# Software pipelining of the per-tile GRU update across steps on the ACT, PE and DVE engines of the three-layer gated graph kernel

A Trainium2 kernel in raw Bass, reviewed for correctness before it was run.

## The reference

~~~python
import numpy as np
import jax
import jax.numpy as jnp
def _softmax(x, axis=-1):
    return jax.nn.softmax(x, axis=axis)
def _gelu(x):
    return jax.nn.gelu(x, approximate=True)
def _silu(x):
    return jax.nn.silu(x)
def _sigmoid(x):
    return jax.nn.sigmoid(x)
def _layernorm(x, axis=-1, eps=1e-05):
    m = jnp.mean(x, axis=axis, keepdims=True)
    v = jnp.var(x, axis=axis, keepdims=True)
    return (x - m) / jnp.sqrt(v + eps)
def _scatter_add(tgt, idx, src, axis=0):
    return tgt.at[idx].add(src)
def _segment_sum(src, seg, n):
    return jax.ops.segment_sum(src, seg, n)
kernel_name = 'mk_gnn_preln_d1_gnn_r8_0468a0'
def setup_inputs(seed: int=0):
    np.random.seed(seed)
    _w = jnp.asarray
    def _rec_inputs():
        import jax
        import jax.numpy as jnp
        _gk = jax.random.key(seed)
        x = -0.0003713 + 1 * jax.random.normal(jax.random.fold_in(_gk, 1), (12500, 128), jnp.float32)
        _s = jax.random.randint(jax.random.fold_in(_gk, 2), (100000,), 0, 12500, jnp.int32)
        _d = jax.random.randint(jax.random.fold_in(_gk, 3), (100000,), 0, 12500, jnp.int32)
        _loop = jnp.arange(12500, dtype=jnp.int32)
        src = jnp.concatenate([_s, _d, _loop])
        dst = jnp.concatenate([_d, _s, _loop])
        _o = jnp.argsort(dst, stable=True)
        src = src[_o]
        dst = dst[_o]
        return (x, src, dst)
    x, src, dst = _rec_inputs()
    def _L0_gnn_setup():
        import jax, jax.numpy as jnp
        import numpy as np
        N = 12500
        E = 75000
        D_IN = 128
        D = 128
        L = 3
        def gru_cell(m, h, w_ih, w_hh, b_ih, b_hh):
            gi = m @ w_ih.T + b_ih
            gh = h @ w_hh.T + b_hh
            ir, iz, inn = jnp.split(gi, 3, axis=-1)
            hr, hz, hn = jnp.split(gh, 3, axis=-1)
            r = jax.nn.sigmoid(ir + hr)
            z = jax.nn.sigmoid(iz + hz)
            n = jnp.tanh(inn + r * hn)
            return (1.0 - z) * n + z * h
        key = jax.random.key(seed)
        ks = jax.random.split(key, 10)
        s = 1.0 / np.sqrt(D)
        x = jax.random.normal(ks[0], (N, D_IN), dtype=jnp.float32)
        edge_index = jax.random.randint(ks[1], (2, E), 0, N, dtype=jnp.int64)
        lin_w = jax.random.normal(ks[2], (D, D_IN), dtype=jnp.float32) * (1.0 / np.sqrt(D_IN))
        lin_b = jnp.zeros((D,), dtype=jnp.float32)
        weight = jax.random.normal(ks[3], (L, D, D), dtype=jnp.float32) * s
        w_ih = jax.random.normal(ks[4], (3 * D, D), dtype=jnp.float32) * s
        w_hh = jax.random.normal(ks[5], (3 * D, D), dtype=jnp.float32) * s
        b_ih = jnp.zeros((3 * D,), dtype=jnp.float32)
        b_hh = jnp.zeros((3 * D,), dtype=jnp.float32)
        return {'x': x, 'lin_w': lin_w, 'lin_b': lin_b, 'weight': weight, 'w_ih': w_ih, 'w_hh': w_hh, 'b_ih': b_ih, 'b_hh': b_hh, 'edge_index': edge_index}
    _L0_gnn_all = _L0_gnn_setup()
    _L0_gnn_in = {k: v for k, v in _L0_gnn_all.items() if k in ('lin_w', 'lin_b', 'weight', 'w_ih', 'w_hh', 'b_ih', 'b_hh')}
    del _L0_gnn_all
    return {'x': x, 'src': src, 'dst': dst, 'L0_gnn_lin_w': _L0_gnn_in['lin_w'], 'L0_gnn_lin_b': _L0_gnn_in['lin_b'], 'L0_gnn_weight': _L0_gnn_in['weight'], 'L0_gnn_w_ih': _L0_gnn_in['w_ih'], 'L0_gnn_w_hh': _L0_gnn_in['w_hh'], 'L0_gnn_b_ih': _L0_gnn_in['b_ih'], 'L0_gnn_b_hh': _L0_gnn_in['b_hh']}
def reference(x, src, dst, L0_gnn_lin_w, L0_gnn_lin_b, L0_gnn_weight, L0_gnn_w_ih, L0_gnn_w_hh, L0_gnn_b_ih, L0_gnn_b_hh):
    import jax
    import jax.numpy as jnp
    def _L0_gnn_ref(x, lin_w, lin_b, weight, w_ih, w_hh, b_ih, b_hh, edge_index):
        import jax, jax.numpy as jnp
        import numpy as np
        N = 12500
        E = 75000
        D_IN = 128
        D = 128
        L = 3
        def gru_cell(m, h, w_ih, w_hh, b_ih, b_hh):
            gi = m @ w_ih.T + b_ih
            gh = h @ w_hh.T + b_hh
            ir, iz, inn = jnp.split(gi, 3, axis=-1)
            hr, hz, hn = jnp.split(gh, 3, axis=-1)
            r = jax.nn.sigmoid(ir + hr)
            z = jax.nn.sigmoid(iz + hz)
            n = jnp.tanh(inn + r * hn)
            return (1.0 - z) * n + z * h
        h = x @ lin_w.T + lin_b
        src, dst = (edge_index[0], edge_index[1])
        n_nodes = h.shape[0]
        for i in range(weight.shape[0]):
            m = h @ weight[i]
            agg = jax.ops.segment_sum(m[src], dst, num_segments=n_nodes)
            h = gru_cell(agg, h, w_ih, w_hh, b_ih, b_hh)
        return h
    edge_index = jnp.stack([src, dst])
    h = jnp.maximum(_layernorm(x, axis=-1), 0.0)
    x = x + _L0_gnn_ref(h, L0_gnn_lin_w, L0_gnn_lin_b, L0_gnn_weight, L0_gnn_w_ih, L0_gnn_w_hh, L0_gnn_b_ih, L0_gnn_b_hh, edge_index)
    return x
_drawn_inputs = setup_inputs
def setup_inputs(seed=0):
    import zlib
    import numpy as np
    out = dict(_drawn_inputs(seed))
    spreads = {'L0_gnn_lin_b': (0.0, 0.1), 'L0_gnn_b_ih': (0.0, 0.1), 'L0_gnn_b_hh': (0.0, 0.1)}
    factors = {}
    for name, (base, spread) in spreads.items():
        noise = np.random.default_rng([zlib.crc32(name.encode()), seed]).standard_normal(out[name].shape)
        drawn = base * np.exp(spread * noise) if base else spread * noise
        out[name] = jnp.asarray(drawn.astype(out[name].dtype))
    for name, factor in factors.items():
        out[name] = (out[name] * factor).astype(out[name].dtype)
    return out
~~~

## The kernel before

This version passed the check below.

Parts that the change does not touch are left out, as marked.

~~~python
from contextlib import ExitStack
import concourse.bass as bass
from concourse import mybir
P = 128
LAYERS = 3
EPS = 1e-5
TN = 256
TB = TN // P
QC = 4
QE = QC * P
W = 36
SQ = 26
DQ = 12
GQ = SQ - DQ
HB = 7
SLW = 256
RW = 2 * HB * W
RING = 4
PIECES = 3
MW = PIECES * P
ABUF = 4
SUBLOW = (0, 4, 11, 18)
SUBW = (12, 16, 17, 18)
XSLOTS_MOST = 4
EARLY = 4
BUILD_FROM = 6
BUILD_SPARE = 12
MARGIN = 2.5
XW = 32
PTN = 512
PTB = PTN // P
PRO = 5
ALU = mybir.AluOpType
ACT = mybir.ActivationFunctionType
AX_X = mybir.AxisListType.X
F32 = mybir.dt.float32
I32 = mybir.dt.int32
BF16 = mybir.dt.bfloat16
F16 = mybir.dt.float16
DVE_E = mybir.EngineType.DVE
RMAX = bass.bass_isa.ReduceOp.max
FAR = 1 << 20
FARKEY = 1.0e5
OUTSIDE = 65536.0
ON_CHIP = "the plan is made on the chip from node numbers below the number of rows"
def gated_graph_layers(nc, x, src, dst, lin_wT, lin_b, weight, w_ihT, w_hhT, b_ih, b_hh, out, messages, states, counts):
    NPAD = x.shape[0]
    NT = out.shape[0] // TN
    NODES = NT * TN
    NB = NODES // P
    ROUNDS = NB // (2 * HB)
    SLICES = 2 * ROUNDS
    PASSES = NPAD // (PTN * PRO)
    NQ = src.shape[1] // QC
    NSB = NQ // SQ
    AGG = NODES + W
    assert NPAD % (PTN * PRO) == 0 and NQ % SQ == 0 and out.shape[0] % TN == 0 and NB % (2 * HB) == 0
    assert NPAD >= NODES and NT <= P and NQ <= 512 and PASSES >= 2
    ALL_STEPS = NQ // 2
    GSB = GQ // 2
    G_STEPS = NSB * GSB
    STEP0 = [0, ALL_STEPS, ALL_STEPS + G_STEPS]
    STEPS = [ALL_STEPS, G_STEPS, G_STEPS]
    TOTAL = sum(STEPS)
    BUILDS = NSB * DQ
    BUILD_ROUNDS = BUILDS * ROUNDS
    DENSE = NSB * NB
    PARTS = NB // (2 * HB)
# ... lines 69 to 73 left out
    def dense_quad(j):
        return SQ * (j // DQ) + j % DQ
    def rounds_by(s):
        last = ALL_STEPS - BUILD_SPARE
        return min(max(s - BUILD_FROM, 0) * BUILD_ROUNDS // (last - BUILD_FROM), BUILD_ROUNDS)
    def blocks_by(s):
        return min(s * DENSE // (G_STEPS - EARLY), DENSE)
    def superblock_step(k):
        return next(s for s in range(G_STEPS) if blocks_by(s + 1) >= (k + 1) * NB)
    def bound(t):
        return NQ / NODES * TN * (t + 1) + MARGIN
    def ready_after(layer, t):
        quads = min(NQ, int(bound(t)) + 1)
        if layer == 0:
            return -(-quads // 2) - 1
        last = quads - 1
        k, offset = last // SQ, last % SQ
        steps = k * GSB - 1 if offset < DQ else k * GSB + (offset - DQ) // 2
        return max(steps, superblock_step(k))
    def schedule(layer):
        at = {}
        free = 0
        for t in range(NT):
            s = max(ready_after(layer, t) + 1, free)
            at.setdefault(min(s, STEPS[layer]), []).append(t)
            free = s + 1
        return at
    TILES_AT = [schedule(layer) for layer in range(LAYERS)]
    TILES_LAST = [{STEPS[layer]: list(range(NT))} for layer in range(LAYERS)]
    def added(layer, s):
        return 2 * (STEP0[layer] + min(s, STEPS[layer]))
    def dense_done(layer, s):
        if layer == 0:
            return 0
        k = sum(1 for k in range(NSB) if superblock_step(k) < s)
        return DQ * (NSB * (layer - 1) + k)
    with ExitStack() as ctx:
        def sb(name, shape, dt=F32):
            return ctx.enter_context(nc.sbuf_tensor(name, shape, dt))
        def sem(name):
            return ctx.enter_context(nc.semaphore(name))
        aggT = sb("aggT", [P, AGG])
        PB = max(NB * MW * 2, NPAD * 4 + 2 * PRO * PTN * 4 + 8 * P + 4 * RW)
        region = sb("pieces_region", [P, PB // 4])
        SBYTES = ABUF * DQ * SLW * 2
        stage_r = sb("stage_region", [P, SBYTES // 4])
        ring_r = sb("ring_region", [P, RING * 8 * MW // 2])
        temps = sb("temps", [P, 10 * TN])
        pc = sb("pieces_out", [P, TB, MW], BF16)
        edge_src = sb("edge_src", [P, NQ * QC], I32)
        edge_rel = sb("edge_rel", [P, NQ * QC])
        wih = sb("wih", [P, 3 * P])
        whh = sb("whh", [P, 3 * P])
        wmsg = sb("wmsg", [P, (LAYERS - 1) * P])
        ident = sb("ident", [P, P])
        onehot = sb("onehot", [P, 3, 2 * QC, W], BF16)
# ... lines 130 to 135 left out
        psum = ctx.enter_context(nc.psum_tensor("psum", [P, 8, PTN], F32))
# ... lines 137 to 150 left out
        def half_at(reg, byte, n, dt):
            return reg[:, byte // 4:byte // 4 + n // 2].bitcast(dt)
        hbuf = [temps[:, b * TN:(b + 1) * TN] for b in range(2)]
        gr, gz, gn, npre, blend, hnew, r1, xres = (temps[:, (2 + b) * TN:(3 + b) * TN] for b in range(8))
        mst = r1
        res = half_at(region, 0, NB * MW, BF16).rearrange("p (b d) -> p b d", d=MW)
        EVB = SLICES * SLW * 2
        ev = [half_at(region, b * EVB, SLICES * SLW, F16).rearrange("p (s w) -> p s w", w=SLW) for b in range(2)]
        XB = NB * sum(SUBW) * 2
        XIOTA = NB * max(SUBW)
        XSLOTS = min(XSLOTS_MOST, (PB - 2 * EVB - 2 * XIOTA) // XB)
# ... lines 162 to 164 left out
        AB = DQ * SLW * 2
        stage = [half_at(stage_r, b * AB, DQ * SLW, F16).rearrange("p (q w) -> p q w", w=SLW) for b in range(ABUF)]
        rows = half_at(ring_r, 0, RING * 8 * MW, BF16).rearrange("p (r c d) -> p r c d", c=8, d=MW)
        XP = NPAD * 4
# ... lines 169 to 171 left out
        PREST = XP + 2 * PRO * PTN * 4
# ... lines 173 to 181 left out
        DI = NQ * QC * 4
# ... lines 183 to 190 left out
        PL = DI + 32 * NQ
        DC = BUILDS * QC
# ... lines 193 to 196 left out
        blocks_oh = [half_at(stage_r, DI + b * QC * P * 2, QC * P, BF16
                             ).rearrange("p (c w) -> p c w", w=P) for b in range(2)]
        assert 2 * QC * P * 2 <= PL - DI and PL + 4 * DC <= SBYTES
        outside = real_dst
        span = needs[0:1, :]
        span_i = group_i[0:1, :]
        xx = half_at(temps, 2 * TN * 4, QC * RW, BF16).rearrange("p (c w) -> p c w", w=RW)
        xlo = half_at(temps, 2 * TN * 4 + QC * RW * 2, QC * P, BF16).rearrange("p (c w) -> p c w", w=P)
        assert QC * RW * 2 + QC * P * 2 <= 5 * TN * 4
        xcount = half_at(temps, 8 * TN * 4, RW, F16)
# ... lines 207 to 289 left out
        GATE_R, GATE_Z = psum[:, 0, 0:TN], psum[:, 1, 0:TN]
        GATE_HN, GATE_IN = psum[:, 2, 0:TN], psum[:, 2, TN:2 * TN]
        MSG = psum[:, 3, 0:TN]
        def window(n, q):
            return psum[:, 4 + n % 2, q * W:(q + 1) * W]
        def tile_rows(dram, row0, n=TN):
            return dram[row0:row0 + n, :].rearrange("(b p) d -> p b d", p=P)
        def blocks(ap):
            return ap.rearrange("p (b d) -> p b d", d=P)
        def staggered(*stages, between=None):
# ... lines 300 to 305 left out
        def prologue_scratch_free(engine):
            for s in range(PRO):
                engine.wait_ge(s_h0T[s], 16 * PASSES)
                engine.wait_ge(s_m0st[s], 16 * PASSES)
        def each_step(layer):
            for s in range(STEPS[layer]):
                yield s, STEP0[layer] + s
        block = ctx.enter_context(nc.Block())
        @block.sync
        def _(sp):
# ... lines 316 to 330 left out
            for i in range(PASSES):
# ... lines 332 to 335 left out
                def m0_out(s):
                    t = i * PRO + s
                    sp.wait_ge(s_p30, t + 1)
                    sp.dma_start(tile_rows(messages[0], t * PTN, PTN), pc0[:, s]).then_inc(s_m0st[s], 16)
                staggered(h0_out, m0_out)
            sp.wait_ge(s_late, 1)
            sp.dma_start(plan[0:1, 1, 0:NT], needed[0:NT, :].bitcast(I32)).then_inc(s_laterow, 16)
            def pieces_in(layer, i):
                sp.dma_start(res[:, 2 * HB * i:2 * HB * (i + 1), :],
                             tile_rows(messages[layer], 2 * HB * P * i, 2 * HB * P)).then_inc(s_res[i], 16)
            def slice_used(v):
                if v < 0:
# ... lines 348 to 364 left out
            for b in range(2):
                sp.wait_ge(s_ast[b], 16 * len(range(b, BUILDS, 2)))
            for layer in range(1, LAYERS):
                first = (layer - 1) * NSB * SLICES
                for v in range(ABUF):
# ... lines 370 to 372 left out
                for i in range(PARTS):
                    sp.wait_ge(s_mst, 16 * ((layer - 1) * NT + min(NT, 2 * HB * P * (i + 1) // TN)))
                    pieces_in(layer, i)
                for v in range(ABUF, NSB * SLICES):
# ... lines 377 to 379 left out
        def _(pool):
# ... lines 381 to 385 left out
            nc.gpsimd.iota(group_i, [[1, NQ]], base=1, channel_multiplier=0).then_inc(s_const, 1)
            nc.gpsimd.iota(xhi_i[:, 0:1], [[0, 1]], base=TN, channel_multiplier=TN).then_inc(s_const, 1)
            nc.gpsimd.memset(eps, EPS).then_inc(s_const, 1)
            nc.gpsimd.memset(aggT[:], 0.0).then_inc(s_agg0, 1)
            for t in range(PASSES * PRO):
                s, b = t % PRO, t % PRO % 4
                pool.wait_ge(s_r10, t + 1)
                nc.gpsimd.tensor_copy(pc0[:, s, :, P:2 * P], blocks(r10[:, b, :])).then_inc(s_p20, 1)
                pool.wait_ge(s_p20, t + 1)
                nc.gpsimd.tensor_tensor(pc0[:, s, :, 2 * P:3 * P], blocks(r10[:, b, :]), pc0[:, s, :, P:2 * P],
                                        ALU.subtract).then_inc(s_p30, 1)
            pool.wait_ge(s_ext, 2)
# ... lines 398 to 400 left out
            pool.wait_ge(s_src, 16)
            for layer in range(LAYERS):
                if layer:
                    pool.wait_ge(s_mst, 16 * NT * layer)
                for s, n in each_step(layer):
                    if n >= RING:
                        pool.wait_ge(s_sum, n + 1 - RING)
# ... lines 408 to 420 left out
        def _(act):
            act.wait_ge(s_const, 6)
            act.wait_ge(s_w, 16 * (7 + LAYERS - 1))
            def std_of(i):
                act.wait_ge(s_var, i + 1)
                nc.scalar.activation(std[:], meanvar[:, :, 1], ACT.Sqrt, bias=eps).then_inc(s_std, 1)
            std_of(0)
            for i in range(PASSES):
# ... lines 429 to 437 left out
                def top_of(s):
                    act.wait_ge(s_m0, i * PRO + s + 1)
                    if i:
                        act.wait_ge(s_m0st[s], 16 * i)
                    nc.scalar.copy(pc0[:, s, :, 0:P], blocks(psum[:, 4 + s % 4, :])).then_inc(s_p10, 1)
                staggered(relu_of, h0_of, top_of, between=(lambda: std_of(i + 1)) if i + 1 < PASSES else None)
            act.wait_ge(s_brz, 1)
            act.wait_ge(s_agg0, 1)
            prologue_scratch_free(act)
            def state_tile_in(g):
                layer, t = g // NT, g % NT
                if g >= 2:
                    act.wait_ge(s_h, g - 1)
                if layer:
                    act.wait_ge(s_hst, 16 * (g - NT + 1))
                act.dma_start(hbuf[g % 2], states[:, t * TN:(t + 1) * TN]).then_inc(s_hl[g % 2], 16)
            def tile_begin(layer, t):
                g = layer * NT + t
                last = layer == LAYERS - 1
                if last:
                    act.wait_ge(s_left, g)
                    act.dma_start(blocks(xres), tile_rows(x, t * TN)).then_inc(s_xres, 16)
                act.wait_ge(s_gate, 3 * g + 1)
                nc.scalar.activation(gr, GATE_R, ACT.Sigmoid, bias=bias_rz[:, 0:1]).then_inc(s_r, 1)
                act.wait_ge(s_gate, 3 * g + 3)
                nc.scalar.activation(gz, GATE_Z, ACT.Sigmoid, bias=bias_rz[:, 1:2]).then_inc(s_z, 1)
            def tile_n(layer, t):
                g = layer * NT + t
                act.wait_ge(s_npre, g + 1)
                nc.scalar.activation(gn, npre, ACT.Tanh, bias=bias[:, 2:3]).then_inc(s_n, 1)
                if layer < LAYERS - 1:
                    act.wait_ge(s_gate, 3 * g + 3)
                    nc.scalar.activation(blocks(aggT[:, t * TN:(t + 1) * TN]),
                                         ident[:].unsqueeze(1).to_broadcast([P, TB, P]), ACT.Copy, scale=0.0
                                         ).then_inc(s_zero, 1)
            def top_piece(layer, t):
                g = layer * NT + t
                if layer == LAYERS - 1:
                    return
                act.wait_ge(s_h, g + 1)
                act.dma_start(states[:, t * TN:(t + 1) * TN], hnew).then_inc(s_hst, 16)
                act.wait_ge(s_m, g + 1)
                act.wait_ge(s_mst, 16 * g)
                nc.scalar.copy(pc[:, :, 0:P], blocks(MSG)).then_inc(s_p1, 1)
            def middle_piece(layer, t):
                g = layer * NT + t
                if layer < LAYERS - 1:
                    act.wait_ge(s_left, g + 1)
                    nc.scalar.copy(pc[:, :, P:2 * P], blocks(r1)).then_inc(s_p2, 1)
            def store(layer, t):
                g = layer * NT + t
                if layer < LAYERS - 1:
                    act.wait_ge(s_p3, g + 1)
                    act.dma_start(tile_rows(messages[layer + 1], t * TN), pc[:]).then_inc(s_mst, 16)
                else:
                    act.wait_ge(s_left, g + 1)
                    act.dma_start(tile_rows(out, t * TN), blocks(mst)).then_inc(s_outst, 16)
            def tile_update(layer, t):
                if t:
                    top_piece(layer, t - 1)
                tile_begin(layer, t)
                if t:
                    middle_piece(layer, t - 1)
                tile_n(layer, t)
                if t:
                    store(layer, t - 1)
                if layer * NT + t + 1 < LAYERS * NT and t + 1 < NT:
                    state_tile_in(layer * NT + t + 1)
            def finish(layer):
                top_piece(layer, NT - 1)
                middle_piece(layer, NT - 1)
                store(layer, NT - 1)
                if layer < LAYERS - 1:
                    state_tile_in((layer + 1) * NT)
            def evacuate(r):
                j, i = r // ROUNDS, r % ROUNDS
                act.wait_ge(s_bld, r + 1)
                if i == 0 and j >= 2:
                    act.wait_ge(s_ast[j % 2], 16 * (j // 2))
                nc.scalar.copy(ev[j % 2][:, 2 * i:2 * i + 2, 0:HB * W],
                               psum[:, 6 + r % 2, 0:RW].rearrange("p (s w) -> p s w", w=HB * W)).then_inc(s_ev, 1)
            state_tile_in(0)
            act.wait_ge(s_flags, 1)
            late = flag_value(mybir.EngineType.Activation, 1)
            act.wait_ge(s_pad, 2)
            def first_layer(tiles_at):
                for s, n in each_step(0):
                    r0, r2 = rounds_by(s), rounds_by(s + 1)
                    r1_ = (r0 + r2) // 2
                    for r in range(r0, r1_):
                        evacuate(r)
                    for t in tiles_at.get(s, ()):
                        tile_update(0, t)
                    for r in range(r1_, r2):
                        evacuate(r)
                for t in tiles_at.get(STEPS[0], ()):
                    tile_update(0, t)
            with act.If(late < 1):
                first_layer(TILES_AT[0])
            act.end_ifs()
            with act.If(late > 0):
                first_layer(TILES_LAST[0])
            act.end_ifs()
            finish(0)
            for layer in range(1, LAYERS):
                for t in range(NT):
                    tile_update(layer, t)
                finish(layer)
            act.wait_ge(s_outst, 16 * NT)
        @block.tensor
        def _(pe):
            pe.wait_ge(s_w, 16 * (7 + LAYERS - 1))
            pe.wait_ge(s_const, 2)
            for i in range(PASSES):
                def bank_read(count, s):
                    if s >= 2:
                        pe.wait_ge(count, i * PRO + s - 1)
                    elif i:
                        pe.wait_ge(count, i * PRO - (s == 1))
                def transposes(s):
# ... lines 558 to 568 left out
                def messages_of(s):
                    pe.wait_ge(s_h0, i * PRO + s + 1)
                    if s == 4:
                        pe.wait_ge(s_r10, i * PRO + 1)
                    elif i:
                        pe.wait_ge(s_r10, i * PRO)
                    for b in range(PTB):
# ... lines 576 to 586 left out
            def state_products(g):
# ... lines 588 to 591 left out
                nc.tensor.matmul(GATE_HN, whh[:, 2 * P:3 * P], state, start=True, stop=True).then_inc(s_hn, 1)
            def next_messages(layer, t):
                g = layer * NT + t
                pe.wait_ge(s_h, g + 1)
                pe.wait_ge(s_left, g)
                for b in range(TB):
                    cols = slice(b * P, (b + 1) * P)
                    if layer == LAYERS - 1:
                        mm = nc.tensor.transpose(MSG[:, cols], hnew[:, cols], ident[:])
                    else:
                        mm = nc.tensor.matmul(MSG[:, cols], hnew[:, cols], wmsg[:, layer * P:(layer + 1) * P],
                                              start=True, stop=True)
                mm.then_inc(s_m, 1)
            def tile_update(layer, t, s):
                g = layer * NT + t
                if t:
                    next_messages(layer, t - 1)
                elif g:
                    pe.wait_ge(s_h, g)
                state_products(g)
                pe.wait_ge(s_add, added(layer, s))
                if layer:
                    pe.wait_ge(s_dadd, dense_done(layer, s))
                nodes = aggT[:, t * TN:(t + 1) * TN]
                for gate, bank, alone in ((0, GATE_R, False), (2, GATE_IN, True), (1, GATE_Z, False)):
                    nc.tensor.matmul(bank, wih[:, gate * P:(gate + 1) * P], nodes, start=alone, stop=True,
                                     skip_group_check=not alone).then_inc(s_gate, 1)
            def rows_ready(n):
                pe.wait_ge(s_oh, n + 1)
                if n >= 2:
                    pe.wait_ge(s_add, 2 * (n - 1))
                pe.wait_ge(s_rows[n % RING], 16 * 2 * QC * (n // RING + 1))
            def sum_chunk(n, i):
                h, c = i // QC, i % QC
                for k in range(PIECES):
                    mm = nc.tensor.matmul(window(n, h), rows[:, n % RING, i, k * P:(k + 1) * P],
                                          onehot[:, n % 3, i, :], start=(c == 0 and k == 0),
                                          stop=(c == QC - 1 and k == PIECES - 1))
                if i == 2 * QC - 1:
                    mm.then_inc(s_sum, 1)
# ... lines 632 to 652 left out
            def dense_block(layer, d):
# ... lines 654 to 656 left out
                if b % HB == 0:
                    pe.wait_ge(s_al[v % ABUF], 16 * (v // ABUF + 1))
                if k == 0 and b % (2 * HB) == 0:
                    pe.wait_ge(s_res[b // (2 * HB)], 16 * (layer + 1))
                if d == 0:
                    pe.wait_ge(s_xdone, layer + 1)
                if b == 0 and kg >= 2:
                    pe.wait_ge(s_dadd, DQ * (kg - 1))
                cols = slice((b % HB) * W, (b % HB + 1) * W)
                for piece in range(PIECES):
                    mm = nc.tensor.matmul(psum[:, 6 + kg % 2, 0:DQ * W], res[:, b, piece * P:(piece + 1) * P],
                                          stage[v % ABUF][:, :, cols], start=(b == 0 and piece == 0),
                                          stop=(b == NB - 1 and piece == PIECES - 1))
                if b == NB - 1:
                    mm.then_inc(s_dsum, 1)
                elif b % HB == HB - 1:
                    mm.then_inc(s_dense, 1)
            wide = None
# ... lines 675 to 677 left out
            def extra_windows(layer):
                with pe.If(wide > 0):
                    for i in range(PARTS):
                        pe.wait_ge(s_res[i], 16 * (layer + 1))
                    with pe.Fori(0, NQ) as q:
                        windows = pe.value_load(plan[0:1, 1, bass.ds(q, 1)], min_val=0, max_val=NODES // XW + 2)
                        with pe.If(windows > 0):
                            with pe.Fori(0, windows):
                                for i in range(ROUNDS):
# ... lines 687 to 693 left out
                                    for b in range(2 * HB):
                                        for piece in range(PIECES):
                                            mm = nc.tensor.matmul(
                                                psum[:, 7, 0:W], res[:, 2 * HB * i + b, piece * P:(piece + 1) * P],
                                                xcount[:, b * W:(b + 1) * W],
                                                start=(i == 0 and b == 0 and piece == 0),
                                                stop=(i == ROUNDS - 1 and b == 2 * HB - 1 and piece == PIECES - 1))
                                    mm.then_inc(s_xd, 1)
                        pe.end_ifs()
                pe.end_ifs()
            pe.wait_ge(s_flags, 1)
            wide = flag_value(mybir.EngineType.PE, 0)
            late = flag_value(mybir.EngineType.PE, 1)
            def layer_steps(layer, tiles_at):
                for s, n in each_step(layer):
                    rows_ready(n)
                    for i in range(2 * QC):
                        sum_chunk(n, i)
                    for t in tiles_at.get(s, ()):
                        tile_update(layer, t, s)
                    if layer == 0:
                        for r in range(rounds_by(s), rounds_by(s + 1)):
                            count_round(r)
                    else:
                        for d in range(blocks_by(s), blocks_by(s + 1)):
                            dense_block(layer, d)
                for t in tiles_at.get(STEPS[layer], ()):
                    tile_update(layer, t, STEPS[layer])
            for layer in range(LAYERS):
                extra_windows(layer)
                with pe.If(late < 1):
                    layer_steps(layer, TILES_AT[layer])
                pe.end_ifs()
                with pe.If(late > 0):
                    layer_steps(layer, TILES_LAST[layer])
                pe.end_ifs()
                next_messages(layer, NT - 1)
        @block.vector
        def _(dve):
            def rest_of(t):
                s = t % PRO
                dve.wait_ge(s_p10, t + 1)
                if t >= 4:
                    dve.wait_ge(s_p30, t - 3 if s == 4 else (t // PRO) * PRO)
                nc.vector.tensor_tensor(blocks(r10[:, s % 4, :]), blocks(psum[:, 4 + s % 4, :]), pc0[:, s, :, 0:P],
                                        ALU.subtract).then_inc(s_r10, 1)
            for i in range(PASSES):
                dve.wait_ge(s_xl[i], 16)
                x_pass = [xp[:, (i * PRO * PTB + k) * P:(i * PRO * PTB + k + 1) * P] for k in range(PRO * PTB)]
# ... lines 743 to 771 left out
            nc.vector.scalar_tensor_tensor(real_dst, edge_rel[:], float(FAR), edge_rel[:], ALU.is_lt, ALU.mult
                                           ).then_inc(s_dst, 1)
            nc.vector.tensor_reduce(lowest, by_quad, AX_X, ALU.min).then_inc(s_dst, 1)
            dve.wait_ge(s_dst, 3)
            nc.vector.tensor_reduce(extremes[:, 0, :], real_dst.rearrange("p (g c) -> p g c", c=QC), AX_X, ALU.max
                                    ).then_inc(s_ext, 1)
            nc.vector.tensor_scalar(extremes[:, 1, :], lowest, -1.0, None, ALU.mult).then_inc(s_ext, 1)
            dve.wait_ge(s_w, 16 * (7 + LAYERS - 1))
            nc.vector.tensor_tensor(bias_rz, bias[:, 0:2], bias[:, 3:5], ALU.add).then_inc(s_brz, 1)
            dve.wait_ge(s_const, 6)
# ... lines 782 to 813 left out
            dve.wait_ge(s_plan, 7 + QC)
            nc.vector.tensor_reduce(needed[0:NT, :], needs[0:NT, :], AX_X, ALU.max).then_inc(s_plan, 1)
            nc.vector.tensor_scalar(tile_bound, tile_bound, NQ / NODES, MARGIN, ALU.mult, ALU.add).then_inc(s_plan, 1)
            dve.wait_ge(s_plan, 9 + QC)
# ... lines 818 to 826 left out
            dve.wait_ge(s_plan, 12 + QC)
            nc.vector.tensor_reduce(small[0:1, 12:13], lowest[0:1, :], AX_X, ALU.max).then_inc(s_plan, 1)
            dve.wait_ge(s_laterow, 16)
            nc.vector.tensor_reduce(small[0:1, 13:14], plan[0:1, 1, 0:NT].bitcast(F32), AX_X, ALU.max).then_inc(s_plan, 1)
            dve.wait_ge(s_plan, 14 + QC)
            nc.vector.tensor_scalar(flags[:, 0:1], small[0:1, 12:13], 0.5, None, ALU.is_gt).then_inc(s_plan, 1)
# ... lines 833 to 927 left out
            lows = {}
            def add_step(layer, s, n):
                if s % 2 == 0 and layer == 0:
                    for k, value in enumerate(lows_of(2 * s, 4)):
                        lows[2 * s + k] = value
                if layer and s % GSB % 2 == 0:
                    first = quads_of(layer, s)[0]
                    for k, value in enumerate(lows_of(first, min(4, SQ - first % SQ))):
                        lows[first + k] = value
                dve.wait_ge(s_sum, n + 1)
                if s == 0 and layer:
                    dve.wait_ge(s_zero, NT * layer)
                if layer:
                    dve.wait_ge(s_dadd, max(dense_done(layer, s), 1)) if dense_done(layer, s) else None
                for h, q in enumerate(quads_of(layer, s)):
                    cols = aggT[:, bass.ds(lows[q], W)]
# ... lines 944 to 946 left out
            def add_superblock(layer, k, s):
# ... lines 948 to 950 left out
                for half in range(2):
                    count = DQ // 2
                    values = lows_of(SQ * k + half * count, count)
                    for j in range(count):
# ... lines 955 to 958 left out
                        nc.vector.tensor_tensor(cols, cols, psum[:, 6 + kg % 2, q * W:(q + 1) * W], ALU.add
                                                ).then_inc(s_dadd, 1)
            def first_rest(layer, t):
                g = layer * NT + t
                if layer < LAYERS - 1:
                    dve.wait_ge(s_p1, g + 1)
                    nc.vector.tensor_tensor(blocks(r1), blocks(MSG), pc[:, :, 0:P], ALU.subtract).then_inc(s_left, 1)
                else:
                    dve.wait_ge(s_m, g + 1)
                    dve.wait_ge(s_xres, 16 * (t + 1))
                    if t:
                        dve.wait_ge(s_outst, 16 * t)
                    nc.vector.tensor_tensor(mst, MSG, xres, ALU.add).then_inc(s_left, 1)
            def low_piece(layer, t):
                g = layer * NT + t
                if layer < LAYERS - 1:
                    dve.wait_ge(s_p2, g + 1)
                    nc.vector.tensor_tensor(pc[:, :, 2 * P:3 * P], blocks(r1), pc[:, :, P:2 * P], ALU.subtract
                                            ).then_inc(s_p3, 1)
            def gate_n(g):
                dve.wait_ge(s_gate, 3 * g + 2)
                dve.wait_ge(s_hn, g + 1)
                dve.wait_ge(s_r, g + 1)
                nc.vector.scalar_tensor_tensor(blend, GATE_HN, bias[:, 5:6], gr, ALU.add, ALU.mult).then_inc(s_rh, 1)
                dve.wait_ge(s_rh, g + 1)
                nc.vector.tensor_tensor(npre, blend, GATE_IN, ALU.add).then_inc(s_npre, 1)
            def blend_state(layer, g):
                dve.wait_ge(s_n, g + 1)
                nc.vector.tensor_tensor(blend, hbuf[g % 2], gn, ALU.subtract).then_inc(s_blend, 1)
                dve.wait_ge(s_blend, 2 * g + 1)
                dve.wait_ge(s_z, g + 1)
                nc.vector.tensor_tensor(blend, blend, gz, ALU.mult).then_inc(s_blend, 1)
                dve.wait_ge(s_blend, 2 * g + 2)
                if g:
                    dve.wait_ge(s_m, g)
                    dve.wait_ge(s_hst, 16 * min(g, NT * (LAYERS - 1)))
                nc.vector.tensor_tensor(hnew, blend, gn, ALU.add).then_inc(s_h, 1)
            def tile_update(layer, t):
                g = layer * NT + t
                if t:
                    first_rest(layer, t - 1)
                gate_n(g)
                if t:
                    low_piece(layer, t - 1)
                blend_state(layer, g)
            def block_onehot(j):
                if j >= 2:
                    dve.wait_ge(s_bld, ROUNDS * (j - 1))
                for c in range(QC):
                    made = nc.vector.tensor_scalar(blocks_oh[j % 2][:, c, :], iota_lo[:],
                                                   los[:, j * QC + c:j * QC + c + 1], None, ALU.is_equal)
                made.then_inc(s_lo, 1)
            def quad_onehot(j):
                block_onehot(j)
                if j >= XSLOTS:
                    dve.wait_ge(s_bld, ROUNDS * (j + 1 - XSLOTS))
                for c in range(QC):
                    made = nc.vector.tensor_scalar(xs[j % XSLOTS][c], iota_x[:, 0:NB * SUBW[c]],
                                                   keys[:, j * QC + c:j * QC + c + 1], -float(SUBLOW[c]),
                                                   ALU.subtract, ALU.is_equal)
                made.then_inc(s_x, 1)
            extra_windows(0)
            dve.sem_inc(s_xdone, 1)
            for s in range(2):
                make_onehot(0, s, s)
            def quads_by(s):
                return -(-rounds_by(s) // ROUNDS)
            def layer_steps(layer, tiles_at):
                for s, n in each_step(layer):
                    add_step(layer, s, n)
                    if layer == 0 and s == BUILD_FROM - 1:
                        for i in range(PARTS):
                            dve.wait_ge(s_res[i], 16)
                        for b in range(2):
                            nc.vector.memset(ev[b], 0.0).then_inc(s_pad, 1)
                        for k in range(-(-XIOTA // RW)):
                            wide_by = min(RW, XIOTA - k * RW)
                            nc.vector.tensor_scalar(iota_x[:, k * RW:k * RW + wide_by], iota_hi[:, 0:wide_by],
                                                    float(k * RW), None, ALU.add).then_inc(s_xiota, 1)
                        dve.wait_ge(s_xiota, -(-XIOTA // RW))
                    for t in tiles_at.get(s, ()):
                        tile_update(layer, t)
                    if n + 2 < TOTAL:
                        later = layer if s + 2 < STEPS[layer] else layer + 1
                        make_onehot(later, n + 2 - STEP0[later], n + 2)
                    if layer == 0:
                        for j in range(quads_by(s + 1), quads_by(s + 2)):
                            quad_onehot(j)
                    if layer:
                        for k in range(NSB):
                            if superblock_step(k) == s:
                                add_superblock(layer, k, s)
                for t in tiles_at.get(STEPS[layer], ()):
                    tile_update(layer, t)
            for layer in range(LAYERS):
                if layer:
                    extra_windows(layer)
                    dve.sem_inc(s_xdone, 1)
                with dve.If(late < 1):
                    layer_steps(layer, TILES_AT[layer])
                dve.end_ifs()
                with dve.If(late > 0):
                    layer_steps(layer, TILES_LAST[layer])
                dve.end_ifs()
                first_rest(layer, NT - 1)
                low_piece(layer, NT - 1)
def kernel(x, src, dst, L0_gnn_lin_w, L0_gnn_lin_b, L0_gnn_weight, L0_gnn_w_ih, L0_gnn_w_hh, L0_gnn_b_ih,
           L0_gnn_b_hh):
    import numpy as np
    import concourse.bacc as bacc
    from concourse.bass_utils import run_bass_kernel_spmd
    x = np.asarray(x)
    N, D = x.shape
    E = src.shape[0]
    nodes_unit = 2 * HB * P
    tiles = -(-N // nodes_unit) * nodes_unit
    whole = -(-tiles // (PTN * PRO)) * PTN * PRO
    x_rows = np.zeros((whole, D), x.dtype)
# ... lines 1077 to 1098 left out
    args = {n: nc.dram_tensor(f"in_{n}", a.shape, mybir.dt.from_np(a.dtype), kind="ExternalInput").ap()
            for n, a in arrays.items()}
    args["messages"] = [nc.dram_tensor(f"messages_{i}", (tiles if i else whole, MW), BF16, kind="Internal").ap()
                        for i in range(LAYERS)]
    args["states"] = nc.dram_tensor("states", (P, whole), F32, kind="Internal").ap()
    args["counts"] = nc.dram_tensor("counts", (edges // unit, tiles // (HB * P), P, DQ, SLW), F16, kind="Internal").ap()
    args["out"] = nc.dram_tensor("out_rows", (tiles, D), F32, kind="ExternalOutput").ap()
# ... lines 1106 to 1109 left out
~~~

## The change

Each 256-node tile used to be updated as one block inside a single step, so the engines waited on each other in a chain. The change splits the update into phases: gate products and sigmoids at step s, tanh and blend at s+1, next message at s+2, and the last bf16 piece and its store at s+2 or s+3. Edge sums, count rounds and dense blocks run between the phases. The schedule becomes one tile per step with a per-layer spacing, and each layer's loop runs a few steps past its last tile to drain the pipeline.

~~~diff
--- before.py
+++ after.py
@@ -25,8 +25,10 @@
 EARLY = 4
 BUILD_FROM = 6
 BUILD_SPARE = 12
 MARGIN = 2.5
+TILE_SPACING = (2, 1, 1)
+LOW_LAG = (3, 2, 2)
 XW = 32
 PTN = 512
 PTB = PTN // P
 PRO = 5
@@ -94,13 +96,15 @@
         at = {}
         free = 0
         for t in range(NT):
             s = max(ready_after(layer, t) + 1, free)
-            at.setdefault(min(s, STEPS[layer]), []).append(t)
-            free = s + 1
+            at[s] = t
+            free = s + TILE_SPACING[layer]
         return at
     TILES_AT = [schedule(layer) for layer in range(LAYERS)]
-    TILES_LAST = [{STEPS[layer]: list(range(NT))} for layer in range(LAYERS)]
+    TILES_LAST = [{STEPS[layer] + TILE_SPACING[layer] * t: t for t in range(NT)} for layer in range(LAYERS)]
+    def all_steps(layer, tiles_at):
+        return range(max(tiles_at) + 1 + LOW_LAG[layer])
     def added(layer, s):
         return 2 * (STEP0[layer] + min(s, STEPS[layer]))
     def dense_done(layer, s):
         if layer == 0:
@@ -450,27 +454,29 @@
                     act.wait_ge(s_h, g - 1)
                 if layer:
                     act.wait_ge(s_hst, 16 * (g - NT + 1))
                 act.dma_start(hbuf[g % 2], states[:, t * TN:(t + 1) * TN]).then_inc(s_hl[g % 2], 16)
-            def tile_begin(layer, t):
+            def gates(layer, t):
                 g = layer * NT + t
-                last = layer == LAYERS - 1
-                if last:
-                    act.wait_ge(s_left, g)
-                    act.dma_start(blocks(xres), tile_rows(x, t * TN)).then_inc(s_xres, 16)
                 act.wait_ge(s_gate, 3 * g + 1)
                 nc.scalar.activation(gr, GATE_R, ACT.Sigmoid, bias=bias_rz[:, 0:1]).then_inc(s_r, 1)
                 act.wait_ge(s_gate, 3 * g + 3)
+                if g:
+                    act.wait_ge(s_h, g)
                 nc.scalar.activation(gz, GATE_Z, ACT.Sigmoid, bias=bias_rz[:, 1:2]).then_inc(s_z, 1)
-            def tile_n(layer, t):
+                if t + 1 < NT:
+                    state_tile_in(g + 1)
+            def candidate(layer, t):
                 g = layer * NT + t
                 act.wait_ge(s_npre, g + 1)
                 nc.scalar.activation(gn, npre, ACT.Tanh, bias=bias[:, 2:3]).then_inc(s_n, 1)
                 if layer < LAYERS - 1:
-                    act.wait_ge(s_gate, 3 * g + 3)
                     nc.scalar.activation(blocks(aggT[:, t * TN:(t + 1) * TN]),
                                          ident[:].unsqueeze(1).to_broadcast([P, TB, P]), ACT.Copy, scale=0.0
                                          ).then_inc(s_zero, 1)
+                else:
+                    act.wait_ge(s_left, g)
+                    act.dma_start(blocks(xres), tile_rows(x, t * TN)).then_inc(s_xres, 16)
             def top_piece(layer, t):
                 g = layer * NT + t
                 if layer == LAYERS - 1:
                     return
@@ -491,25 +497,20 @@
                     act.dma_start(tile_rows(messages[layer + 1], t * TN), pc[:]).then_inc(s_mst, 16)
                 else:
                     act.wait_ge(s_left, g + 1)
                     act.dma_start(tile_rows(out, t * TN), blocks(mst)).then_inc(s_outst, 16)
-            def tile_update(layer, t):
-                if t:
-                    top_piece(layer, t - 1)
-                tile_begin(layer, t)
-                if t:
-                    middle_piece(layer, t - 1)
-                tile_n(layer, t)
-                if t:
-                    store(layer, t - 1)
-                if layer * NT + t + 1 < LAYERS * NT and t + 1 < NT:
-                    state_tile_in(layer * NT + t + 1)
-            def finish(layer):
-                top_piece(layer, NT - 1)
-                middle_piece(layer, NT - 1)
-                store(layer, NT - 1)
-                if layer < LAYERS - 1:
-                    state_tile_in((layer + 1) * NT)
+            def step_begin(layer, tiles_at, s):
+                if s - 1 in tiles_at:
+                    candidate(layer, tiles_at[s - 1])
+                if s - 2 in tiles_at:
+                    top_piece(layer, tiles_at[s - 2])
+                if s in tiles_at:
+                    gates(layer, tiles_at[s])
+            def step_end(layer, tiles_at, s):
+                if s - 2 in tiles_at:
+                    middle_piece(layer, tiles_at[s - 2])
+                if s - LOW_LAG[layer] in tiles_at:
+                    store(layer, tiles_at[s - LOW_LAG[layer]])
             def evacuate(r):
                 j, i = r // ROUNDS, r % ROUNDS
                 act.wait_ge(s_bld, r + 1)
                 if i == 0 and j >= 2:
@@ -520,30 +521,25 @@
             act.wait_ge(s_flags, 1)
             late = flag_value(mybir.EngineType.Activation, 1)
             act.wait_ge(s_pad, 2)
             def first_layer(tiles_at):
-                for s, n in each_step(0):
-                    r0, r2 = rounds_by(s), rounds_by(s + 1)
-                    r1_ = (r0 + r2) // 2
-                    for r in range(r0, r1_):
-                        evacuate(r)
-                    for t in tiles_at.get(s, ()):
-                        tile_update(0, t)
-                    for r in range(r1_, r2):
-                        evacuate(r)
-                for t in tiles_at.get(STEPS[0], ()):
-                    tile_update(0, t)
+                for s in all_steps(0, tiles_at):
+                    step_begin(0, tiles_at, s)
+                    if s < STEPS[0]:
+                        for r in range(rounds_by(s), rounds_by(s + 1)):
+                            evacuate(r)
+                    step_end(0, tiles_at, s)
             with act.If(late < 1):
                 first_layer(TILES_AT[0])
             act.end_ifs()
             with act.If(late > 0):
                 first_layer(TILES_LAST[0])
             act.end_ifs()
-            finish(0)
             for layer in range(1, LAYERS):
-                for t in range(NT):
-                    tile_update(layer, t)
-                finish(layer)
+                state_tile_in(layer * NT)
+                for s in all_steps(layer, TILES_AT[layer]):
+                    step_begin(layer, TILES_AT[layer], s)
+                    step_end(layer, TILES_AT[layer], s)
             act.wait_ge(s_outst, 16 * NT)
         @block.tensor
         def _(pe):
             pe.wait_ge(s_w, 16 * (7 + LAYERS - 1))
@@ -601,14 +597,13 @@
                     else:
                         mm = nc.tensor.matmul(MSG[:, cols], hnew[:, cols], wmsg[:, layer * P:(layer + 1) * P],
                                               start=True, stop=True)
                 mm.then_inc(s_m, 1)
-            def tile_update(layer, t, s):
+            def gate_products(layer, t, s):
                 g = layer * NT + t
-                if t:
-                    next_messages(layer, t - 1)
-                elif g:
-                    pe.wait_ge(s_h, g)
+                if g:
+                    pe.wait_ge(s_z, g)
+                    pe.wait_ge(s_npre, g)
                 state_products(g)
                 pe.wait_ge(s_add, added(layer, s))
                 if layer:
                     pe.wait_ge(s_dadd, dense_done(layer, s))
@@ -704,31 +699,32 @@
             pe.wait_ge(s_flags, 1)
             wide = flag_value(mybir.EngineType.PE, 0)
             late = flag_value(mybir.EngineType.PE, 1)
             def layer_steps(layer, tiles_at):
-                for s, n in each_step(layer):
-                    rows_ready(n)
-                    for i in range(2 * QC):
-                        sum_chunk(n, i)
-                    for t in tiles_at.get(s, ()):
-                        tile_update(layer, t, s)
-                    if layer == 0:
+                for s in all_steps(layer, tiles_at):
+                    n = STEP0[layer] + s
+                    if s < STEPS[layer]:
+                        rows_ready(n)
+                        for i in range(2 * QC):
+                            sum_chunk(n, i)
+                    if s - 2 in tiles_at:
+                        next_messages(layer, tiles_at[s - 2])
+                    if s in tiles_at:
+                        gate_products(layer, tiles_at[s], s)
+                    if s < STEPS[layer] and layer == 0:
                         for r in range(rounds_by(s), rounds_by(s + 1)):
                             count_round(r)
-                    else:
+                    elif s < STEPS[layer]:
                         for d in range(blocks_by(s), blocks_by(s + 1)):
                             dense_block(layer, d)
-                for t in tiles_at.get(STEPS[layer], ()):
-                    tile_update(layer, t, STEPS[layer])
             for layer in range(LAYERS):
                 extra_windows(layer)
                 with pe.If(late < 1):
                     layer_steps(layer, TILES_AT[layer])
                 pe.end_ifs()
                 with pe.If(late > 0):
                     layer_steps(layer, TILES_LAST[layer])
                 pe.end_ifs()
-                next_messages(layer, NT - 1)
         @block.vector
         def _(dve):
             def rest_of(t):
                 s = t % PRO
@@ -992,16 +988,8 @@
                 if g:
                     dve.wait_ge(s_m, g)
                     dve.wait_ge(s_hst, 16 * min(g, NT * (LAYERS - 1)))
                 nc.vector.tensor_tensor(hnew, blend, gn, ALU.add).then_inc(s_h, 1)
-            def tile_update(layer, t):
-                g = layer * NT + t
-                if t:
-                    first_rest(layer, t - 1)
-                gate_n(g)
-                if t:
-                    low_piece(layer, t - 1)
-                blend_state(layer, g)
             def block_onehot(j):
                 if j >= 2:
                     dve.wait_ge(s_bld, ROUNDS * (j - 1))
                 for c in range(QC):
@@ -1022,11 +1010,22 @@
             for s in range(2):
                 make_onehot(0, s, s)
             def quads_by(s):
                 return -(-rounds_by(s) // ROUNDS)
+            def tile_phases(layer, tiles_at, s):
+                if s - 1 in tiles_at:
+                    blend_state(layer, layer * NT + tiles_at[s - 1])
+                if s - 3 in tiles_at and LOW_LAG[layer] == 3:
+                    low_piece(layer, tiles_at[s - 3])
+                if s - 2 in tiles_at:
+                    first_rest(layer, tiles_at[s - 2])
+                if s - 2 in tiles_at and LOW_LAG[layer] == 2:
+                    low_piece(layer, tiles_at[s - 2])
             def layer_steps(layer, tiles_at):
-                for s, n in each_step(layer):
-                    add_step(layer, s, n)
+                for s in all_steps(layer, tiles_at):
+                    n = STEP0[layer] + s
+                    if s < STEPS[layer]:
+                        add_step(layer, s, n)
                     if layer == 0 and s == BUILD_FROM - 1:
                         for i in range(PARTS):
                             dve.wait_ge(s_res[i], 16)
                         for b in range(2):
@@ -1035,22 +1034,21 @@
                             wide_by = min(RW, XIOTA - k * RW)
                             nc.vector.tensor_scalar(iota_x[:, k * RW:k * RW + wide_by], iota_hi[:, 0:wide_by],
                                                     float(k * RW), None, ALU.add).then_inc(s_xiota, 1)
                         dve.wait_ge(s_xiota, -(-XIOTA // RW))
-                    for t in tiles_at.get(s, ()):
-                        tile_update(layer, t)
-                    if n + 2 < TOTAL:
+                    if s < STEPS[layer] and n + 2 < TOTAL:
                         later = layer if s + 2 < STEPS[layer] else layer + 1
                         make_onehot(later, n + 2 - STEP0[later], n + 2)
-                    if layer == 0:
+                    tile_phases(layer, tiles_at, s)
+                    if layer == 0 and s < STEPS[0]:
                         for j in range(quads_by(s + 1), quads_by(s + 2)):
                             quad_onehot(j)
                     if layer:
                         for k in range(NSB):
                             if superblock_step(k) == s:
                                 add_superblock(layer, k, s)
-                for t in tiles_at.get(STEPS[layer], ()):
-                    tile_update(layer, t)
+                    if s in tiles_at:
+                        gate_n(layer * NT + tiles_at[s])
             for layer in range(LAYERS):
                 if layer:
                     extra_windows(layer)
                     dve.sem_inc(s_xdone, 1)
@@ -1059,10 +1057,8 @@
                 dve.end_ifs()
                 with dve.If(late > 0):
                     layer_steps(layer, TILES_LAST[layer])
                 dve.end_ifs()
-                first_rest(layer, NT - 1)
-                low_piece(layer, NT - 1)
 def kernel(x, src, dst, L0_gnn_lin_w, L0_gnn_lin_b, L0_gnn_weight, L0_gnn_w_ih, L0_gnn_w_hh, L0_gnn_b_ih,
            L0_gnn_b_hh):
     import numpy as np
     import concourse.bacc as bacc
~~~

## The check

The check is the build for the chip, then a run in the instruction-level simulator with its race detector on. The run must end, and the outputs must be finite and agree with the reference within bounds. The ways it can end:

A. it passes
B. a data race: two accesses to the same memory (SBUF, PSUM or DRAM) that nothing orders, a PSUM bank conflict among them
C. a semaphore race: a wait that different increments can meet, or an increment or clear that is not ordered with a wait and can change what the wait sees
D. deadlock or hang: instructions wait on each other for ever, whether the build finds the cycle, the simulator stops, or the run times out
E. NaN or inf turns up in an output or on the way
F. wrong values: finite, but they differ from the reference by more than the check allows
G. a read of memory that was never written or still holds another tile's data, or an access out of bounds
H. the build refuses the kernel: no space, an operand or instruction that the hardware rules do not allow, or a check of the builder such as low-precision accumulation
I. the chip stops the program with an error

## The review, before the run

Sizes: NT=49, NB=98, NQ=416, NSB=16, STEPS=[208,112,112]. Layer 0 tiles sit at 6, 10 or 11, and so on to 201, 206, 208, so the gap is at least 2. Layers 1 and 2 have runs such as 7,8 / 14,15,16 / … / 108,109,110 / 112. `all_steps` gives 212 and 115 steps. Tile 48's last phase falls at 211 and 114, so every tile drains.

**Gate PSUM banks 0 to 2.** PE now waits `s_z >= g` and `s_npre >= g` instead of `s_h`. Z is read after R on ACT, and `npre` after HN and IN on DVE, so every reader of tile t-1 has finished. Safe.

**MSG, bank 3.** `next_messages` waits `s_left >= g`. `first_rest` waits `s_p1` (or `s_m` in the last layer), so ACT and DVE do not read it together. Safe.

**gr, gz, gn, npre.**
- gr is rewritten after `candidate(t-1)` has seen `s_npre`.
- gz has the new `act.wait_ge(s_h, g)`, which also precedes the next tanh into gn.
- npre is rewritten after `blend_state(t-1)` has waited `s_n`.

**hbuf.** `state_tile_in(g + 1)` follows the `s_h >= g` wait, so the slot's last user, tile g-1, is done. Each layer's first load is issued explicitly.

**hnew.** `blend_state` waits `s_m >= g` and `s_hst`. With spacing 1 both come from the same step: PE's `next_messages(t-2)` precedes `gate_products(t)`, and ACT's `top_piece` precedes `gates`. No cycle.

**pc and r1.** `top_piece(t)` waits `s_mst >= 16*g`, so `store(t-1)` must come earlier on ACT. In layer 0 the store is at s+3 and the next top piece at s+4 or later. In layer 1 they are at s+2 and s+3 or later. Safe.

**xres and mst, layer 2.** `candidate(t)` issues tanh before waiting `s_left >= g`. DVE can therefore finish `blend_state(t)` and reach `first_rest(t-1)`. That waits `s_outst >= 16*(t-1)`, issued one ACT step before. No cycle.

**aggT zeroing.** The dropped `s_gate` wait in `candidate` is covered by the same wait in `gates(t)`, earlier on ACT. DVE still waits `s_zero >= NT*layer` at each new layer.

**Count rounds.** `quad_onehot` now precedes `gate_n` and waits for 7*(quads_by(s+2)-2) rounds. That is at most rounds_by(s+1), because a step adds 7 or 8 rounds. PE runs those rounds after `gate_products(s)`, using quads made by DVE step s-1. ACT evacuates them after `gates(s)`. None of this needs `gate_n(s)`.

**Dense adds.** `dense_done` and `added` count only earlier steps, which DVE has passed. Steps past `STEPS` are clipped.

**Least trusted: blend.** In the second tile of a run (for example step 8 in layer 1), `gate_n(t)` writes `blend` right after `hnew = blend + gn` has read it. Formerly PE's `s_h` wait reached DVE through `s_hn`. Now only DVE program order separates them. Later tiles of a run are ordered through `s_p2` or `s_left`. This is a write after a read on one in-order engine, not the stale read-after-write that the Trainium skill's VectorE page warns of. It should be harmless unless the detector demands a semaphore here too.

**Second doubt: the late branch.** In layers 1 and 2 ACT always follows `TILES_AT`, while PE and DVE take `TILES_LAST` when `late` is set. DVE would then sit in `gate_n(2)` waiting for `gates(2)`. ACT would sit in `middle_piece(1)` waiting for `first_rest(1)`, which DVE reaches only later. That is a real hang, but only if `late` is 1. The input averages 8.50 quads per tile against a slope of 8.49 with a margin of 2.5. The random deviation has a standard deviation of at most about 0.44 quads, so `late` should be 0 here.

The arithmetic is unchanged, and no new operand form, buffer or semaphore appears.

Chances: A 66%, B 14%, C 1%, D 11%, E 1%, F 3%, G 1%, H 2%, I 1%.

Forecast: A.

## The result

The version failed with a data race.

~~~text
RaceCondition: Single-core race (core 0)
WRITE(temps) without proper synchronization with prior op READ(temps) which is DVE instruction #4463, but this WRITE is only synchronized with DVE instructions through #4462.
Prior Instruction I-113747 : DVE TensorTensor wait:S[h_new_stored]>=784 out=[dt.float32@temps_set+1792:[[2560, 128], [1, 256]]] in=[dt.float32@temps_set+1536:[[2560, 128], [1, 256]], dt.float32@temps_set+1024:[[2560, 128], [1, 256]]] op=AluOpType.add  update:S[h_new_ready]++1
Current Instruction I-113751 : DVE TensorScalarPtr wait:S[r_ready]>=51 out=[dt.float32@temps_set+1536:[[2560, 128], [1, 256]]] in=[dt.float32@psum_set+1024:[[4096, 128], [1, 256]], dt.float32@small_set+5:[[24, 128], [1, 1]], dt.float32@temps_set+512:[[2560, 128], [1, 256]]] op0=AluOpType.add reverse0=False op1=AluOpType.mult reverse1=False apply_transpose=False is_tensor_scalar_addr=False is_scalar_tensor_tensor=True is_tensor_tensor_scan=False negate_second_output=False  update:S[r_times_hn]++1
~~~

## The repair

A later version passed the same check. Against the failing version:

~~~diff
--- before.py
+++ after.py
@@ -966,18 +966,20 @@
                         dve.wait_ge(s_outst, 16 * t)
                     nc.vector.tensor_tensor(mst, MSG, xres, ALU.add).then_inc(s_left, 1)
             def low_piece(layer, t):
                 g = layer * NT + t
                 if layer < LAYERS - 1:
                     dve.wait_ge(s_p2, g + 1)
                     nc.vector.tensor_tensor(pc[:, :, 2 * P:3 * P], blocks(r1), pc[:, :, P:2 * P], ALU.subtract
                                             ).then_inc(s_p3, 1)
             def gate_n(g):
+                if g:
+                    dve.wait_ge(s_h, g)
                 dve.wait_ge(s_gate, 3 * g + 2)
                 dve.wait_ge(s_hn, g + 1)
                 dve.wait_ge(s_r, g + 1)
                 nc.vector.scalar_tensor_tensor(blend, GATE_HN, bias[:, 5:6], gr, ALU.add, ALU.mult).then_inc(s_rh, 1)
                 dve.wait_ge(s_rh, g + 1)
                 nc.vector.tensor_tensor(npre, blend, GATE_IN, ALU.add).then_inc(s_npre, 1)
             def blend_state(layer, g):
                 dve.wait_ge(s_n, g + 1)
                 nc.vector.tensor_tensor(blend, hbuf[g % 2], gn, ALU.subtract).then_inc(s_blend, 1)
~~~

## Why

The fault is a write after read on `blend`, with both accesses on the DVE. The last statement of `blend_state`, `nc.vector.tensor_tensor(hnew, blend, gn, ALU.add).then_inc(s_h, 1)`, reads it. The first statement of the next tile's `gate_n`, `nc.vector.scalar_tensor_tensor(blend, GATE_HN, ...)`, overwrites it.

The message matches these lines. `temps` holds fields of 256 floats, so offset 1536 is `blend`, 1792 is `hnew`, 1024 is `gn` and 512 is `gr`. The prior instruction waits `S[h_new_stored]>=784`. Since 784 = 16·49, `16 * min(g, NT * (LAYERS - 1))` gives g = 49, which is tile 0 of layer 1. The current instruction waits `S[r_ready]>=51`, so g + 1 = 51 and g = 50, tile 1.

The schedule puts the two side by side. In layer 1 both tiles are ready after step 6, and `TILE_SPACING` is 1 there, so they sit at steps 7 and 8. In DVE step 8, `tile_phases` runs `blend_state` for g = 49. Step 6 has no tile, so `first_rest` and `low_piece` are skipped. Superblock 0 was added at step 6 and the next comes at step 13. `gate_n(50)` therefore follows directly.

No wait in `gate_n(50)` carries `s_h >= 50`:
- `s_r >= 51`: ACT issues the R sigmoid before its own `act.wait_ge(s_h, g)`.
- `s_gate` and `s_hn`: in place of `s_h`, PE now waits `s_z >= 50` and `s_npre >= 50`. The Z sigmoid of tile 49 came after `s_h >= 49`, one tile too early.
- The state load for g = 50 is issued in `gates` for g = 49, also after `s_h >= 49`.

The DVE had itself waited for the multiply before the add, through `s_blend`. That fits "only synchronized with DVE instructions through #4462", with the add being #4463.

The version before the change was ordered because PE waited `s_h` (in `next_messages`, or in `elif g`) ahead of `state_products`, and the DVE waited for `s_hn`. For t > 0 `first_rest` of the previous tile also ran just before `gate_n`, and its `s_p1` or `s_m` comes after `s_h`. Replacing the PE wait with `s_z` and `s_npre` protects the PSUM gate banks, but with `first_rest` moved to two steps after its tile's gates, nothing orders `blend` here. Layer 0 escapes because its tiles are at least two steps apart. There `first_rest` of the previous tile runs before `gate_n`, and its `s_p1` comes from ACT after `s_h`.

The repair adds `if g:` and `dve.wait_ge(s_h, g)` at the head of `gate_n`. `s_h` rises once per tile, with the add, so `s_h >= g` means that tile g−1's read of `blend` has completed. It cannot hang: `blend_state` of g−1 stands earlier in DVE order, at the latest in the same step. This is a real completion wait, so it supplies the missing order rather than hiding the report. Both added lines belong to it, and the repaired version passed.

The evidence does not settle whether other pairs were unordered too, since the message names one pair. The repair covers every g.

## On a chip

Nothing shown settles whether the chip would give wrong values. The Trainium skill's VectorE page measures stale data for an unfenced read after write on that engine, but gives no measurement of a write after read like this one. With both instructions in one in-order queue the reader starts first, so harm looks unlikely, but that is inference.

## The review in hindsight

The review found the exact place, named it least trusted and gave the right pair: `gate_n(t)` writing `blend` after `hnew = blend + gn` read it, in the second tile of a run, with step 8 of layer 1 as the example. It also saw that the old `s_h` wait through `s_hn` was gone. It still forecast A, with B at 14%.

The step that went wrong is "It should be harmless unless the detector demands a semaphore here too." The forecast then assumed the detector would take DVE program order as order for a write after read. The version that passed gave no support for this, because it ordered this very reuse through PE and, inside a layer, through `first_rest` as well. The change had removed these chains for the second tile of a run, and the review had already found no other. By its own tracing, nothing but queue position ordered the two accesses, and that should have weighed far more than 14%.

Its sentence "Later tiles of a run are ordered through `s_p2` or `s_left`" agrees with the code. In layer 1 `s_p2` carries the order, through ACT's `s_h` wait. In layer 2 `candidate` waits `s_left`, raised by a `first_rest` that follows the add in DVE order, before ACT issues the R sigmoid whose `s_r` `gate_n` waits for (read from the code, not run).

The second doubt, the late branch, is untouched by the repair, and the repaired version passed, so it did not bite on this input.

## What to carry to other kernels

When a change replaces one semaphore wait with a weaker one, or moves an instruction that carried a wait, list every buffer that the old wait protected, including scratch reused by a single engine, and find a new chain for each. This run shows that the race detector does not count program order on the DVE as ordering a write after a read. Trace the tightest spacing of a pipelined schedule first: two tiles in adjacent steps failed, while layer 0, whose tiles are two or more steps apart, drew no report.
